# A change to a kernel

A Trainium2 kernel in raw Bass. Each change is traced through the code before it is run; then its result is given, and at the end why.

## The inputs

From the reference program:

~~~python
kernel_name = 'mk_decoder_preln_d1_seqx_r8_ae37d6'
~~~

The reference program's inputs, by name, type and shape:

~~~text
x: float32 [32, 64, 512]
ctx_4096: float32 [32, 64, 512]
L0_attn_qkv_w: float32 [12288, 512]
L0_attn_out_w: float32 [512, 4096]
L0_attn_gate_w: float32 [4096, 512]
L0_attn_norm_w: float32 [4096]
L0_xattn_Wq: float32 [64, 64]
L0_xattn_bq: float32 [64]
L0_xattn_Wk: float32 [64, 64]
L0_xattn_bk: float32 [64]
L0_xattn_Wv: float32 [64, 64]
L0_xattn_bv: float32 [64]
L0_ffn_identity: float32 [512, 512]
~~~

## The kernel

This version passes the check below. Parts that the changes do not touch are left out, as marked.

~~~python
from contextlib import ExitStack
import numpy as np
import concourse.bass as bass
from concourse import mybir
from concourse.alu_op_type import AluOpType as ALU
ACT = mybir.ActivationFunctionType
AX = mybir.AxisListType
F32 = mybir.dt.float32
F32R = mybir.dt.float32r
P = 128
B, SEQ, D = 32, 64, 512
TOKENS = B * SEQ
TILES = TOKENS // P
CH = D // P
HEADS, HD = 32, 128
HG = 2
GROUPS = HEADS // HG
TB = 4
BT = TOKENS // TB
TT = BT // P
EPS = 1e-5
LAYER_IDX, N_LAYERS = 1, 32
def decay_table():
    f = np.float32
    base = f(1.0 / 2.0 ** (8.0 / HEADS))
    factor = f(1.0 - LAYER_IDX / (N_LAYERS - 1 + 1e-5) + 1e-5)
    slope = (base ** (np.arange(HEADS, dtype=f) + f(1.0)) * factor).astype(np.float64)
    m = np.arange(P)[:, None, None]
    n = np.arange(P)[None, None, :]
    seen = (n >= m) & (n // SEQ == m // SEQ)
    return np.where(seen, np.exp(-slope[None, :, None] * np.maximum(n - m, 0)), 0.0).astype(f)
def decoder_layer(nc, x, ctx_in, w_qkv, w_gate, w_out, norm_w, decay, ident_in, wq_in, wk_in, wv_in, bq_in, bk_in,
                  bv_in, eye_in, out):
    with ExitStack() as both:
        def sb(stack, name, shape, dt=F32):
            return stack.enter_context(nc.sbuf_tensor(name, shape, dt))
        def sem(name):
            return both.enter_context(nc.semaphore(name))
        bank = both.enter_context(nc.psum_tensor("bank", [P, 8, 512], F32))
# ... lines 40 to 47 left out
def wait_apart(eng, sem, value, passed):
    eng.wait_ge(sem, value)
    eng.sem_inc(passed, 1)
def attention(nc, sb, sem, bank, attn_acc, sq_acc, ident, ones, x, w_qkv, w_gate, w_out, norm_w, decay, ident_in):
    with ExitStack() as own:
        xn_hi = sb(own, "xn_hi", [P, CH, TOKENS], F32R)
        xn_lo = sb(own, "xn_lo", [P, CH, TOKENS], F32R)
# ... lines 55 to 95 left out
        x_t = x.rearrange("b s d -> (b s) d").rearrange("(k t p) d -> k p t d", t=TT, p=P)
        with nc.Block() as block:
            @block.sync
            def _(sp):
                sp.dma_start(ident[:, :], ident_in).then_inc(const_landed, 16)
                for k in range(TB):
                    sp.dma_start(attn_acc[:, k * TT:(k + 1) * TT], x_t[k]).then_inc(x_landed[k], 16)
                sp.dma_start(raw[:, 0], w_qkv[0, 0]).then_inc(raw_landed[0], 16)
                sp.dma_start(raw[:, 1], w_qkv[0, 1]).then_inc(raw_landed[1], 16)
                sp.dma_start(normw[:, :], norm_w).then_inc(normw_landed, 16)
                sp.dma_start(decays[:, :, :], decay[:, 0:HG, :]).then_inc(decay_landed, 16)
                def rest_of_group(g):
                    sp.wait_ge(w_ready, g * 5 + (wq + 1))
                    sp.dma_start(raw[:, 0], w_qkv[g, 2]).then_inc(raw_landed[0], 16)
                    sp.wait_ge(w_ready, g * 5 + (wk + 1))
                    sp.dma_start(raw[:, 1], w_gate[g]).then_inc(raw_landed[1], 16)
                    sp.wait_ge(w_ready, g * 5 + (wv + 1))
                    sp.dma_start(raw[:, 0], w_out[g]).then_inc(raw_landed[0], 16)
                with nc.Fori(0, GROUPS - 1, engines=[sp.engine], hint_back_edge=True) as g:
                    rest_of_group(g)
                    sp.wait_ge(w_ready, g * 5 + (wo + 1))
                    sp.dma_start(raw[:, 0], w_qkv[g + 1, 0]).then_inc(raw_landed[0], 16)
                    sp.dma_start(raw[:, 1], w_qkv[g + 1, 1]).then_inc(raw_landed[1], 16)
                    sp.wait_ge(scores_ready, (g + 1) * (TB * HG))
                    sp.dma_start(decays[:, :, :], decay[:, bass.ds((g + 1) * HG, HG), :]).then_inc(decay_landed, 16)
                rest_of_group(GROUPS - 1)
            @block.gpsimd
            def _(pool):
                nc.gpsimd.memset(minus_half[:, :], -0.5).then_inc(consts_set, 1)
                nc.gpsimd.memset(ones[:, :], 1.0).then_inc(consts_set, 1)
                nc.gpsimd.memset(sq_acc[:, :], 0.0).then_inc(sq_made, HG)
                pool.wait_ge(consts_set, 2)
                for t in range(TILES):
                    pool.wait_ge(var_ready, t + 1)
                    nc.gpsimd.tensor_scalar(rstd[:, t % 2:t % 2 + 1], mv[:, t % 2, 1:2], EPS, None,
                                            ALU.add).then_inc(eps_added, 1)
                    pool.wait_ge(eps_added, t + 1)
                    nc.gpsimd.tensor_tensor(rstd[:, t % 2:t % 2 + 1], rstd[:, t % 2:t % 2 + 1], minus_half[:, :],
                                            ALU.pow).then_inc(rstd_ready, 1)
                pool.wait_ge(xn_ready, TILES)
                nc.gpsimd.memset(attn_acc[:, :, :], 0.0).then_inc(out_added, TT)
                def squares(g, tb, first=False):
                    for h in range(HG):
                        n = g * (TB * HG) + (tb * HG + h)
                        pool.wait_ge(attn_ready, n + 1)
                        pool.wait_ge(sq_made, n + HG)
                        if not (first and tb == 0 and h == 0):
                            pool.wait_ge(sq_added, n)
                        nc.gpsimd.tensor_tensor(sq[:, :], attn[:, h], attn[:, h], ALU.mult).then_inc(sq_made, 1)
                        pool.wait_ge(sq_made, n + HG + 1)
                        acc = sq_acc[:, tb * BT:(tb + 1) * BT]
                        nc.gpsimd.tensor_tensor(acc, acc, sq[:, :], ALU.add).then_inc(sq_added, 1)
                for tb in range(TB):
                    squares(0, tb, True)
                with nc.Fori(1, GROUPS, engines=[pool.engine], hint_back_edge=True) as g:
                    for tb in range(TB):
                        squares(g, tb)
            @block.scalar
            def _(act):
                def cut_hi(g, w):
                    ab, nth, per = ((0, (0, 0, 1, 0, 2)[w], 3) if w in (wq, wv, wo) else (1, (w - wk) // 2, 2))
                    act.wait_ge(raw_landed[ab], g * (16 * per) + 16 * (nth + 1))
                    if w == wo:
                        for h in range(HG):
                            i = nc.scalar.activation(w_hi[:, w, h * D:(h + 1) * D], raw[:, ab, h * D:(h + 1) * D],
                                                     ACT.Copy, scale=normw[:, bass.ds(g * HG + h, 1)])
                        i.then_inc(hi_cut, 1)
                    else:
                        nc.scalar.activation(w_hi[:, w], raw[:, ab], ACT.Copy).then_inc(hi_cut, 1)
                def sigmoids_qk(u):
                    for j in range(2 * HG):
                        act.wait_ge(qk_mm, u * (2 * HG) + (j + 1))
                        nc.scalar.activation(qk[:, j // HG, j % HG], bank[:, j], ACT.Sigmoid).then_inc(qk_sig, 1)
                def step(g, tb, last=False):
                    u = g * TB + tb
                    if tb == TB - 1 and not last:
                        act.wait_ge(v_mm, u * 2 + 1)
                        cut_hi(g + 1, wq)
                        cut_hi(g + 1, wk)
                    for j in range(2):
                        act.wait_ge(v_mm, u * 2 + (j + 1))
                        nc.scalar.activation(v[:, 2 * j:2 * j + 2], bank[:, j].rearrange("p (t n) -> p t n", t=2),
                                             ACT.Sigmoid).then_inc(v_sig, 1)
                    if tb == 0:
                        cut_hi(g, wo)
                    if tb == TB - 1 and not last:
                        cut_hi(g + 1, wv)
                    for h in range(HG):
                        act.wait_ge(g_mm, u * HG + (h + 1))
                        nc.scalar.activation(gate[:, h], bank[:, 4 + h], ACT.Sigmoid).then_inc(gate_ready, 1)
                    for h in range(HG):
                        act.wait_ge(pv_mm, u * HG + (h + 1))
                        act.wait_ge(sq_made, u * HG + (h + 1))
                        nc.scalar.activation(attn[:, h], bank[:, 6 + h], ACT.Copy).then_inc(attn_ready, 1)
                    if tb == TB - 1 and not last:
                        cut_hi(g + 1, wg)
                    for h in range(HG):
                        act.wait_ge(y_made, u * HG + (h + 1))
                        nc.scalar.activation(y_hi[:, h], gate[:, h], ACT.Copy).then_inc(y_hi_ready, 1)
                    if not (last and tb == TB - 1):
                        sigmoids_qk(u + 1)
                for t in range(TILES):
                    act.wait_ge(xn_turned, t + 1)
                    nc.scalar.activation(xn_hi[:, :, t * P:(t + 1) * P],
                                         bank[:, t % 4].rearrange("p (c n) -> p c n", c=CH),
                                         ACT.Copy).then_inc(xn_hi_ready, 1)
                    if t < 4:
                        cut_hi(0, t)
                act.wait_ge(normw_landed, 16)
                sigmoids_qk(0)
                with nc.Fori(0, GROUPS - 1, engines=[act.engine], hint_back_edge=True) as g:
                    for tb in range(TB):
                        step(g, tb)
                for tb in range(TB):
                    step(GROUPS - 1, tb, True)
            @block.vector
            def _(dve):
                def cut_lo(g, w):
                    ab = 0 if w in (wq, wv, wo) else 1
                    dve.wait_ge(hi_cut, g * 5 + (w + 1))
                    if w == wo:
                        for h in range(HG):
                            i = nc.vector.scalar_tensor_tensor(
                                out=w_lo[:, w, h * D:(h + 1) * D], in0=raw[:, ab, h * D:(h + 1) * D],
                                scalar=normw[:, bass.ds(g * HG + h, 1)],
                                in1=w_hi[:, w, h * D:(h + 1) * D].bitcast(F32), op0=ALU.mult, op1=ALU.subtract)
                    else:
                        i = nc.vector.tensor_tensor(w_lo[:, w], raw[:, ab], w_hi[:, w].bitcast(F32), ALU.subtract)
                    i.then_inc(w_ready, 1)
                def silus_qk(u):
                    for j in range(2 * HG):
                        dve.wait_ge(qk_sig, u * (2 * HG) + (j + 1))
                        o = qk[:, j // HG, j % HG]
                        nc.vector.tensor_tensor(o, bank[:, j], o, ALU.mult).then_inc(qk_ready, 1)
                def step(g, tb, last=False):
                    u = g * TB + tb
                    if tb == TB - 1 and not last:
# ... lines 233 to 265 left out
                def lo(t):
                    dve.wait_ge(xn_hi_ready, t + 1)
                    s = slice(t * P, (t + 1) * P)
                    nc.vector.tensor_tensor(xn_lo[:, :, s], bank[:, t % 4].rearrange("p (c n) -> p c n", c=CH),
                                            xn_hi[:, :, s].bitcast(F32), ALU.subtract).then_inc(xn_lo_ready, 1)
                def statistics(t):
                    if t % TT == 0:
                        dve.wait_ge(x_landed[t // TT], 16)
                    nc.vector.bn_stats(stats[:, t % 2], attn_acc[:, t]).then_inc(stats_done, 1)
                    dve.wait_ge(stats_done, t + 1)
                    nc.vector.bn_aggr(mv[:, t % 2], stats[:, t % 2]).then_inc(var_ready, 1)
# ... lines 277 to 290 left out
                silus_qk(0)
                with nc.Fori(0, GROUPS - 1, engines=[dve.engine], hint_back_edge=True) as g:
                    for tb in range(TB):
                        step(g, tb)
# ... lines 295 to 297 left out
            def _(pe):
                def weights(half, w, c, h):
                    return half[:, w, c * HG * HD + h * HD:c * HG * HD + (h + 1) * HD]
                def project(dst, w, h, tb, done):
                    s = slice(tb * BT, (tb + 1) * BT)
                    for c in range(CH):
                        hi = weights(w_hi, w, c, h)
                        nc.tensor.matmul(dst, hi, xn_hi[:, c, s], start=(c == 0), stop=False)
                        nc.tensor.matmul(dst, hi, xn_lo[:, c, s], start=False, stop=False)
                        i = nc.tensor.matmul(dst, weights(w_lo, w, c, h), xn_hi[:, c, s],
                                             start=False, stop=(c == CH - 1))
                    i.then_inc(done, 1)
                def project_qk(g, tb):
                    for j in range(2 * HG):
                        if tb == 0 and j % HG == 0:
                            pe.wait_ge(w_ready, g * 5 + (j // HG + 1))
                        project(bank[:, j], j // HG, j % HG, tb, qk_mm)
                def step(g, tb, last=False):
                    u = g * TB + tb
                    pe.wait_ge(qk_ready, u * (2 * HG) + 2)
                    if tb == 0:
                        pe.wait_ge(w_ready, g * 5 + wv + 1)
                    for i in range(TT):
                        dst = bank[:, i // 2, (i % 2) * HG * HD:(i % 2 + 1) * HG * HD]
                        s = slice(tb * BT + i * P, tb * BT + (i + 1) * P)
                        for c in range(CH):
                            m = slice(c * HG * HD, (c + 1) * HG * HD)
                            nc.tensor.matmul(dst, xn_hi[:, c, s], w_hi[:, wv, m], start=(c == 0), stop=False)
                            nc.tensor.matmul(dst, xn_hi[:, c, s], w_lo[:, wv, m], start=False, stop=False)
                            k = nc.tensor.matmul(dst, xn_lo[:, c, s], w_hi[:, wv, m], start=False, stop=(c == CH - 1))
                        if i % 2:
                            k.then_inc(v_mm, 1)
# ... lines 330 to 348 left out
                            k = nc.tensor.matmul(bank[:, 6 + h, s], v[:, i, h * HD:(h + 1) * HD], scores[:, h, s],
                                                 start=True, stop=True)
                        k.then_inc(pv_mm, 1)
                    if not (last and tb == TB - 1):
                        project_qk(g if tb < TB - 1 else g + 1, (tb + 1) % TB)
                    if tb == 0:
                        pe.wait_ge(w_ready, g * 5 + wo + 1)
                    pe.wait_ge(y_ready, u * HG + HG)
                    for i in range(TT):
                        s = slice(i * P, (i + 1) * P)
                        for h in range(HG):
                            m = slice(h * D, (h + 1) * D)
                            nc.tensor.matmul(bank[:, 4 + i], y_hi[:, h, s], w_hi[:, wo, m], start=(h == 0), stop=False)
                            nc.tensor.matmul(bank[:, 4 + i], y_hi[:, h, s], w_lo[:, wo, m], start=False, stop=False)
                            k = nc.tensor.matmul(bank[:, 4 + i], y_lo[:, h, s], w_hi[:, wo, m],
                                                 start=False, stop=(h == HG - 1))
                        k.then_inc(out_mm, 1)
                pe.wait_ge(const_landed, 16)
                for t in range(TILES):
                    pe.wait_ge(xn_ready, t + 1)
                    if t >= 4:
                        pe.wait_ge(xn_lo_ready, t - 3)
                    for c in range(CH):
                        s = slice(c * P, (c + 1) * P)
                        k = nc.tensor.transpose(bank[:, t % 4, s], xn[:, t % 2, s], ident[:, :])
                    k.then_inc(xn_turned, 1)
                pe.wait_ge(xn_lo_ready, TILES)
                project_qk(0, 0)
                with nc.Fori(0, GROUPS - 1, engines=[pe.engine], hint_back_edge=True) as g:
                    for tb in range(TB):
                        step(g, tb)
                for tb in range(TB):
                    step(GROUPS - 1, tb, True)
def cross_and_ffn(nc, sb, sem, bank, x1, sq_acc, ident, ones, x, ctx_in, wq_in, wk_in, wv_in, bq_in, bk_in, bv_in,
                  eye_in, out):
    with ExitStack() as own:
        xr = sb(own, "xr", [P, TILES, D])
        ms = sb(own, "ms", [P, TILES])
        rrms = sb(own, "rrms", [P, TILES])
        minus_half = sb(own, "minus_half2", [P, TILES])
        ctx = sb(own, "ctx", [P, 2, D])
        ctx_parts = sb(own, "ctx_parts", [P, 2, D], F32R)
        wqk = sb(own, "wqk", [P, 2, P])
        wqk_hi = sb(own, "wqk_hi", [P, 2, P], F32R)
        wqk_lo = sb(own, "wqk_lo", [P, 2, P], F32R)
        bqk = sb(own, "bqk", [P, 2])
        wv = sb(own, "wv", [P, P])
        bv = sb(own, "bv", [P, P])
        q_parts = sb(own, "q_parts", [P, 2, D], F32R)
        k_hi = sb(own, "k_hi", [P, 2, D], F32R)
        k_lo = sb(own, "k_lo", [P, 2, D], F32R)
        minus_max = sb(own, "minus_max", [P, 2, CH])
        row_sum = sb(own, "row_sum", [P, 2, CH])
        row_inv = sb(own, "row_inv", [P, 2, CH])
        prob = sb(own, "prob", [P, 2, CH, D])
        probT_hi = sb(own, "probT_hi", [P, 2, D], F32R)
        probT_lo = sb(own, "probT_lo", [P, 2, D], F32R)
        xn2 = sb(own, "xn2", [P, D])
        v32 = sb(own, "v32", [P, CH, 2, SEQ])
        v_hi = sb(own, "v_hi", [P, CH, 2, P], F32R)
        v_lo = sb(own, "v_lo", [P, CH, 2, P], F32R)
        xn3 = sb(own, "xn3", [P, D])
        xn3_hi = sb(own, "xn3_hi", [P, CH, P], F32R)
        xn3_lo = sb(own, "xn3_lo", [P, CH, P], F32R)
        eye = sb(own, "eye", [P, CH, D])
        eye_hi = sb(own, "eye_hi", [P, CH, D], F32R)
        eye_lo = sb(own, "eye_lo", [P, CH, D], F32R)
        stats = sb(own, "stats2", [P, 2, 6])
        mv = sb(own, "mv2", [P, 2, 2])
        rstd = sb(own, "rstd2", [P, 2])
        names = """summed ms_ready rrms_ready x1_ready consts_landed eye_landed consts_set wqk_hi_cut wqk_cut
            eye_hi_cut eye_cut ctx_hi_ready ctx_ready qk_mm qk_hi_ready qk_ready r_mm max_ready exp_ready inv_ready
            prob_pool prob_dve turned probT_hi_ready probT_ready pv_mm x2_ready ln2_stats ln2_var ln2_eps ln2_rstd xn2_ready
            v_mm v_made v_hi_ready v_ready ln3_stats ln3_var ln3_eps ln3_rstd xn3_ready xn3_turned xn3_hi_ready
            xn3T_ready ffn_mm out_ready stored""".split()
        S = {n: sem("b_" + n) for n in names}
        passed = sem("passed")
        x_back = [sem(f"x_back{i}") for i in range(TB)]
        ctx_landed = [sem(f"ctx_landed{i}") for i in range(2)]
        x_t = x.rearrange("b s d -> (b s) d").rearrange("(k t p) d -> k p t d", t=TT, p=P)
        out_t = out.rearrange("b s d -> (b s) d").rearrange("(t p) d -> t p d", p=P)
        PAIRS = TILES
        Q, K, OUT, MISC = 4, 5, 6, 7
        with nc.Block() as block:
            @block.sync
            def _(sp):
                def load_ctx(b, i):
                    for half in range(2):
                        sp.dma_start(ctx[half * SEQ:(half + 1) * SEQ, i], ctx_in[b]).then_inc(ctx_landed[i], 16)
                for i in range(2):
                    load_ctx(i, i)
                for dst, src in ((wqk[:, 0], wq_in), (wqk[:, 1], wk_in), (bqk[:, 0:1], bq_in), (bqk[:, 1:2], bk_in),
                                 (wv[:, :], wv_in), (bv[:, :], bv_in)):
                    sp.dma_start(dst, src).then_inc(S["consts_landed"], 16)
                for k in range(TB):
                    sp.dma_start(xr[:, k * TT:(k + 1) * TT], x_t[k]).then_inc(x_back[k], 16)
                sp.dma_start(eye[:, :, :], eye_in).then_inc(S["eye_landed"], 16)
                def store(t):
                    sp.wait_ge(S["out_ready"], t + 1)
                    sp.dma_start(out_t[t], x1[:, t]).then_inc(S["stored"], 16)
                def pair(t, first=False):
                    for i in range(2):
                        sp.wait_ge(S["ctx_ready"], t * 2 + (i + 1))
                        load_ctx(t * 2 + (2 + i), i)
                    if not first:
                        store(t - 1)
                pair(0, True)
                with nc.Fori(1, PAIRS - 1, engines=[sp.engine], hint_back_edge=True) as t:
                    pair(t)
                store(PAIRS - 2)
                store(PAIRS - 1)
                sp.wait_ge(S["stored"], 16 * PAIRS)
            @block.gpsimd
            def _(pool):
                nc.gpsimd.memset(minus_half[:, :], -0.5).then_inc(S["consts_set"], 1)
                nc.gpsimd.memset(v_hi[:, :, :, :].bitcast(F32), 0.0).then_inc(S["consts_set"], 1)
                nc.gpsimd.memset(v_lo[:, :, :, :].bitcast(F32), 0.0).then_inc(S["consts_set"], 1)
                pool.wait_ge(S["consts_set"], 3)
                def ctx_lo(b, i):
                    pool.wait_ge(S["ctx_hi_ready"], b + 1)
                    lo = slice(SEQ, P)
                    nc.gpsimd.tensor_tensor(ctx_parts[lo, i], ctx[lo, i], ctx_parts[lo, i].bitcast(F32),
                                            ALU.subtract).then_inc(S["ctx_ready"], 1)
                    pool.wait_ge(S["ctx_ready"], b + 1)
                def inv_root(n, k, t):
                    wait_apart(pool, S[f"ln{n}_var"], t + 1, passed)
                    nc.gpsimd.tensor_scalar(rstd[:, k:k + 1], mv[:, k, 1:2], EPS, None,
                                            ALU.add).then_inc(S[f"ln{n}_eps"], 1)
                    pool.wait_ge(S[f"ln{n}_eps"], t + 1)
                    nc.gpsimd.tensor_tensor(rstd[:, k:k + 1], rstd[:, k:k + 1], minus_half[:, 0:1],
                                            ALU.pow).then_inc(S[f"ln{n}_rstd"], 1)
                def normalise(b, i):
                    for j in range(3):
                        wait_apart(pool, S["inv_ready"], b * CH + (j + 1), passed)
                        nc.gpsimd.tensor_scalar(prob[:, i, j], prob[:, i, j], row_inv[:, i, j:j + 1], None,
                                                ALU.mult).then_inc(S["prob_pool"], 1)
                def pair(t, first=False, last=False):
                    for i in range(2):
                        if not last:
                            pool.wait_ge(*((S["ln2_rstd"], t + 2) if i else (S["prob_pool"], t * 6 + 3)))
                            ctx_lo(t * 2 + (i + 2), i)
                        if not (last and i == 1):
                            normalise(t * 2 + (i + 1), 1 - i)
                        if i == 0 and not first:
                            inv_root(3, 1, t - 1)
                        if i == 0 and not last:
                            inv_root(2, 0, t + 1)
                ctx_lo(0, 0)
                ctx_lo(1, 1)
                pool.wait_ge(S["ms_ready"], 1)
                nc.gpsimd.tensor_tensor(rrms[:, :], ms[:, :], minus_half[:, :], ALU.pow).then_inc(S["rrms_ready"], 1)
                inv_root(2, 0, 0)
                normalise(0, 0)
                pair(0, first=True)
                with nc.Fori(1, PAIRS - 1, engines=[pool.engine], hint_back_edge=True) as t:
                    pair(t)
                pair(PAIRS - 1, last=True)
                inv_root(3, 1, PAIRS - 1)
            @block.scalar
            def _(act):
                def ctx_hi(b, i, nth):
                    act.wait_ge(ctx_landed[i], nth * 32)
                    nc.scalar.activation(ctx_parts[:, i], ctx[:, i], ACT.Copy).then_inc(S["ctx_hi_ready"], 1)
                def qk_hi(b, i):
                    for j, dst in enumerate((q_parts, k_hi)):
                        act.wait_ge(S["qk_mm"], b * 2 + (j + 1))
                        nc.scalar.activation(dst[:, i], bank[:, Q + j], ACT.Identity,
                                             bias=bqk[:, j:j + 1]).then_inc(S["qk_hi_ready"], 1)
                def exps(b, i, j):
                    act.wait_ge(S["max_ready"], b * CH + (j + 1))
                    nc.scalar.activation(prob[:, i, j], bank[:, j % 2], ACT.Exp, bias=minus_max[:, i, j:j + 1],
                                         accum_out=row_sum[:, i, j:j + 1]).then_inc(S["exp_ready"], 1)
                def turned_hi(b, j):
                    act.wait_ge(S["turned"], b * CH + (j + 1))
                    nc.scalar.activation(probT_hi[:, j % 2], bank[:, 2 + j % 2], ACT.Copy)\
                        .then_inc(S["probT_hi_ready"], 1)
                def v_high(t, first):
                    act.wait_ge(S["v_made"], t + 1)
                    if not first:
                        act.wait_ge(S["pv_mm"], t)
                    nc.scalar.activation(v_hi[:, :, :, 0:SEQ], v32[:, :, :, :], ACT.Copy).then_inc(S["v_hi_ready"], 1)
                def xn3_high(t):
                    act.wait_ge(S["xn3_turned"], t + 1)
                    nc.scalar.activation(xn3_hi[:, :, :], bank[:, MISC].rearrange("p (c n) -> p c n", c=CH),
                                         ACT.Copy).then_inc(S["xn3_hi_ready"], 1)
                def pair(t, first=False, last=False):
                    for i in range(2):
                        b = t * 2 + i
                        more = not (last and i == 1)
                        if not last:
                            ctx_hi(b + 2, i, t + 2)
                        turned_hi(b, 0)
                        if more:
                            exps(b + 1, 1 - i, 1)
                        if i == 0:
                            v_high(t, first)
                        if i == 1 and not first:
                            xn3_high(t - 1)
                        turned_hi(b, 1)
                        if more:
                            exps(b + 1, 1 - i, 2)
                        turned_hi(b, 2)
                        if not last:
                            qk_hi(b + 2, i)
                        if more:
                            exps(b + 1, 1 - i, 3)
                        turned_hi(b, 3)
                        if not last:
                            exps(b + 2, i, 0)
                act.wait_ge(S["consts_landed"], 16 * 6)
                nc.scalar.activation(wqk_hi[:, :, :], wqk[:, :, :], ACT.Copy).then_inc(S["wqk_hi_cut"], 1)
                ctx_hi(0, 0, 1)
                ctx_hi(1, 1, 1)
                qk_hi(0, 0)
                for j in range(CH):
                    exps(0, 0, j)
                qk_hi(1, 1)
                exps(1, 1, 0)
                act.wait_ge(S["consts_set"], 3)
                act.wait_ge(S["eye_landed"], 16)
                nc.scalar.activation(eye_hi[:, :, :], eye[:, :, :], ACT.Copy).then_inc(S["eye_hi_cut"], 1)
                pair(0, first=True)
                with nc.Fori(1, PAIRS - 1, engines=[act.engine], hint_back_edge=True) as t:
                    pair(t)
                pair(PAIRS - 1, last=True)
                xn3_high(PAIRS - 1)
            @block.vector
            def _(dve):
                def qk_lo(b, i):
                    lo = slice(SEQ, P)
                    dve.wait_ge(S["qk_hi_ready"], b * 2 + 1)
                    nc.vector.scalar_tensor_tensor(out=q_parts[lo, i], in0=bank[lo, Q], scalar=bqk[lo, 0:1],
                                                   in1=q_parts[lo, i].bitcast(F32), op0=ALU.add,
                                                   op1=ALU.subtract).then_inc(S["qk_ready"], 1)
                    dve.wait_ge(S["qk_hi_ready"], b * 2 + 2)
                    nc.vector.scalar_tensor_tensor(out=k_lo[:, i], in0=bank[:, K], scalar=bqk[:, 1:2],
                                                   in1=k_hi[:, i].bitcast(F32), op0=ALU.add,
                                                   op1=ALU.subtract).then_inc(S["qk_ready"], 1)
                def row_max(b, i, j):
                    dve.wait_ge(S["r_mm"], b * CH + (j + 1))
                    nc.vector.tensor_reduce(minus_max[:, i, j:j + 1], bank[:, j % 2], AX.X, ALU.max,
                                            negate=True).then_inc(S["max_ready"], 1)
                def inverse(b, i, j):
                    dve.wait_ge(S["exp_ready"], b * CH + (j + 1))
                    nc.vector.reciprocal(row_inv[:, i, j:j + 1], row_sum[:, i, j:j + 1]).then_inc(S["inv_ready"], 1)
                def normalise(b, i):
                    dve.wait_ge(S["inv_ready"], b * CH + CH)
                    nc.vector.tensor_scalar(prob[:, i, 3], prob[:, i, 3], row_inv[:, i, 3:4], None,
                                            ALU.mult).then_inc(S["prob_dve"], 1)
                def turned_lo(b, j):
                    dve.wait_ge(S["probT_hi_ready"], b * CH + (j + 1))
                    nc.vector.tensor_tensor(probT_lo[:, j % 2], bank[:, 2 + j % 2], probT_hi[:, j % 2].bitcast(F32),
                                            ALU.subtract).then_inc(S["probT_ready"], 1)
                def make_x1(t):
                    nc.vector.scalar_tensor_tensor(out=x1[:, t], in0=x1[:, t], scalar=rrms[:, bass.ds(t, 1)],
                                                   in1=xr[:, t], op0=ALU.mult, op1=ALU.add)\
                        .then_inc(S["x1_ready"], 1)
                    wait_apart(dve, S["x1_ready"], t + 1, passed)
                def layernorm(n, k, t):
                    nc.vector.bn_stats(stats[:, k], x1[:, t]).then_inc(S[f"ln{n}_stats"], 1)
                    wait_apart(dve, S[f"ln{n}_stats"], t + 1, passed)
                    nc.vector.bn_aggr(mv[:, k], stats[:, k]).then_inc(S[f"ln{n}_var"], 1)
                def normed(n, k, t, dst):
                    dve.wait_ge(S[f"ln{n}_rstd"], t + 1)
                    nc.vector.tensor_scalar(dst[:, :], x1[:, t], mv[:, k, 0:1], rstd[:, k:k + 1], ALU.subtract,
                                            ALU.mult).then_inc(S[f"xn{n}_ready"], 1)
                def make_v(t):
                    dve.wait_ge(S["v_mm"], t + 1)
                    nc.vector.tensor_tensor(v32[:, :, :, :].rearrange("p c b o -> p c (b o)"),
                                            bank[:, MISC].rearrange("p (c n) -> p c n", c=CH),
                                            bv[:, :].rearrange("p (a n) -> p a n", a=1).broadcast_to([P, CH, P]),
                                            ALU.add).then_inc(S["v_made"], 1)
                def xn3_low(t):
                    dve.wait_ge(S["xn3_hi_ready"], t + 1)
                    nc.vector.tensor_tensor(xn3_lo[:, :, :], bank[:, MISC].rearrange("p (c n) -> p c n", c=CH),
                                            xn3_hi[:, :, :].bitcast(F32), ALU.subtract).then_inc(S["xn3T_ready"], 1)
                def add_cross(t):
                    dve.wait_ge(S["pv_mm"], t + 1)
                    nc.vector.tensor_tensor(x1[:, t], x1[:, t], bank[:, OUT], ALU.add).then_inc(S["x2_ready"], 1)
                    wait_apart(dve, S["x2_ready"], t + 1, passed)
                def add_ffn(t):
                    dve.wait_ge(S["ffn_mm"], t + 1)
                    nc.vector.tensor_tensor(x1[:, t], x1[:, t], bank[:, MISC], ALU.add).then_inc(S["out_ready"], 1)
                def v_low(t):
                    dve.wait_ge(S["v_hi_ready"], t + 1)
                    nc.vector.tensor_tensor(v_lo[:, :, :, 0:SEQ], v32[:, :, :, :],
                                            v_hi[:, :, :, 0:SEQ].bitcast(F32), ALU.subtract).then_inc(S["v_ready"], 1)
                def pair(t, first=False, last=False):
                    for i in range(2):
                        b = t * 2 + i
                        more = not (last and i == 1)
                        if more:
                            inverse(b + 1, 1 - i, 0)
                            row_max(b + 1, 1 - i, 1)
                        turned_lo(b, 0)
                        if i == 0 and not first:
                            add_cross(t - 1)
                        if i == 1 and not first:
                            xn3_low(t - 1)
                        if more:
                            inverse(b + 1, 1 - i, 1)
                            row_max(b + 1, 1 - i, 2)
                        if i == 0:
                            v_low(t)
                        turned_lo(b, 1)
                        if i == 0 and not first:
                            layernorm(3, 1, t - 1)
                        if i == 1 and not last:
                            normed(2, 0, t + 1, xn2)
                        if more:
                            inverse(b + 1, 1 - i, 2)
                        if not last:
                            qk_lo(b + 2, i)
                        if more:
                            row_max(b + 1, 1 - i, 3)
                        turned_lo(b, 2)
                        if i == 0 and not first:
                            normed(3, 1, t - 1, xn3)
                        if i == 0 and not last:
                            make_x1(t + 1)
                        if i == 1 and not first:
                            add_ffn(t - 1)
                        if more:
                            inverse(b + 1, 1 - i, 3)
                            normalise(b + 1, 1 - i)
                        if not last:
                            row_max(b + 2, i, 0)
                        turned_lo(b, 3)
                        if i == 0 and not last:
                            layernorm(2, 0, t + 1)
                    if not last:
                        make_v(t + 1)
# ... lines 681 to 701 left out
                nc.vector.tensor_tensor(eye_lo[:, :, :], eye[:, :, :], eye_hi[:, :, :].bitcast(F32),
                                        ALU.subtract).then_inc(S["eye_cut"], 1)
                pair(0, first=True)
                with nc.Fori(1, PAIRS - 1, engines=[dve.engine], hint_back_edge=True) as t:
                    pair(t)
                pair(PAIRS - 1, last=True)
                add_cross(PAIRS - 1)
                layernorm(3, 1, PAIRS - 1)
                normed(3, 1, PAIRS - 1, xn3)
                xn3_low(PAIRS - 1)
                add_ffn(PAIRS - 1)
            @block.tensor
            def _(pe):
                def project(b, i):
                    pe.wait_ge(S["ctx_ready"], b + 1)
                    for j in range(2):
                        nc.tensor.matmul(bank[:, Q + j], wqk_hi[:, j], ctx_parts[:, i], start=True, stop=False)
                        nc.tensor.matmul(bank[:, Q + j], wqk_lo[:, j], ctx_parts[:, i], start=False,
                                         stop=True).then_inc(S["qk_mm"], 1)
                def cross_scores(b, i, j, begun=True):
                    if begun:
                        pe.wait_ge(S["exp_ready"], b * CH + (j - 1))
                    if j == 0:
                        pe.wait_ge(S["qk_ready"], b * 2 + 2)
                    q = q_parts[:, i, j * P:(j + 1) * P]
                    nc.tensor.matmul(bank[:, j % 2], q, k_hi[:, i], start=True, stop=False)
                    nc.tensor.matmul(bank[:, j % 2], q, k_lo[:, i], start=False, stop=True).then_inc(S["r_mm"], 1)
                def turn(b, i, j):
                    if j == 0:
                        pe.wait_ge(S["prob_pool"], b * 3 + 3)
                        pe.wait_ge(S["prob_dve"], b + 1)
                    for k in range(CH):
                        m = nc.tensor.transpose(bank[:, 2 + j % 2, k * P:(k + 1) * P],
                                                prob[:, i, k, j * P:(j + 1) * P], ident[:, :])
                    m.then_inc(S["turned"], 1)
                def weigh(b, i, j):
                    pe.wait_ge(S["probT_ready"], b * CH + (j + 1))
                    cols = slice(i * SEQ, i * SEQ + P)
                    vh = v_hi[:, j].rearrange("p b o -> p (b o)")[:, cols]
                    vl = v_lo[:, j].rearrange("p b o -> p (b o)")[:, cols]
                    nc.tensor.matmul(bank[:, OUT], vh, probT_hi[:, j % 2], start=(i == 0 and j == 0), stop=False)
                    nc.tensor.matmul(bank[:, OUT], vh, probT_lo[:, j % 2], start=False, stop=False)
                    m = nc.tensor.matmul(bank[:, OUT], vl, probT_hi[:, j % 2], start=False,
                                         stop=(i == 1 and j == CH - 1))
                    if i == 1 and j == CH - 1:
                        m.then_inc(S["pv_mm"], 1)
                def values(t, first=False):
                    pe.wait_ge(S["xn2_ready"], t + 1)
                    if not first:
                        pe.wait_ge(S["out_ready"], t - 1)
                    for c in range(CH):
                        m = nc.tensor.matmul(bank[:, MISC, c * P:(c + 1) * P], xn2[:, c * P:(c + 1) * P], wv[:, :],
                                             start=True, stop=True)
                    m.then_inc(S["v_mm"], 1)
                def turn_xn3(t):
                    pe.wait_ge(S["xn3_ready"], t + 1)
                    for c in range(CH):
                        s = slice(c * P, (c + 1) * P)
                        m = nc.tensor.transpose(bank[:, MISC, s], xn3[:, s], ident[:, :])
                    m.then_inc(S["xn3_turned"], 1)
                def ffn(t):
                    pe.wait_ge(S["xn3T_ready"], t + 1)
                    for c in range(CH):
                        nc.tensor.matmul(bank[:, MISC], xn3_hi[:, c], eye_hi[:, c], start=(c == 0), stop=False)
                        nc.tensor.matmul(bank[:, MISC], xn3_hi[:, c], eye_lo[:, c], start=False, stop=False)
                        m = nc.tensor.matmul(bank[:, MISC], xn3_lo[:, c], eye_hi[:, c], start=False,
                                             stop=(c == CH - 1))
                    m.then_inc(S["ffn_mm"], 1)
                def pair(t, first=False, last=False):
                    for i in range(2):
                        b = t * 2 + i
                        more = not (last and i == 1)
                        for j in range(CH):
                            turn(b, i, j)
                            if j < CH - 1 and more:
                                cross_scores(b + 1, 1 - i, j + 1)
                            if j == CH - 1 and not last:
                                cross_scores(b + 2, i, 0)
                            if j == 1 and not last:
                                project(b + 2, i)
                            if (i, j) == (0, 3) and not first:
                                turn_xn3(t - 1)
                            if (i, j) == (1, 2) and not first:
                                ffn(t - 1)
                            if (i, j) == (1, 3) and not last:
                                values(t + 1, first)
                            if (i, j) == (0, 1):
                                pe.wait_ge(S["v_ready"], t + 1)
                                if not first:
                                    pe.wait_ge(S["x2_ready"], t)
                            if j:
                                weigh(b, i, j - 1)
                            elif not (first and i == 0):
                                weigh(b - 1, 1 - i, CH - 1)
                for t in range(TILES):
# ... lines 797 to 807 left out
                pe.wait_ge(S["eye_cut"], 1)
                pair(0, first=True)
                with nc.Fori(1, PAIRS - 1, engines=[pe.engine], hint_back_edge=True) as t:
                    pair(t)
                pair(PAIRS - 1, last=True)
                weigh(2 * PAIRS - 1, 1, CH - 1)
                turn_xn3(PAIRS - 1)
                ffn(PAIRS - 1)
def kernel(x, ctx_4096, L0_attn_qkv_w, L0_attn_out_w, L0_attn_gate_w, L0_attn_norm_w, L0_xattn_Wq, L0_xattn_bq,
           L0_xattn_Wk, L0_xattn_bk, L0_xattn_Wv, L0_xattn_bv, L0_ffn_identity):
    import concourse.bacc as bacc
    from concourse.bass_utils import run_bass_kernel_spmd
    def rows(w):
        w = w.reshape(GROUPS, HG, HD, CH, P).transpose(0, 4, 3, 1, 2)
        return np.ascontiguousarray(w.reshape(GROUPS, P, CH * HG * HD))
# ... lines 823 to 834 left out
    twice = lambda w: np.tile(np.asarray(w).T, (2, 2))
    column = lambda v: np.ascontiguousarray(np.tile(np.asarray(v), 2)[:, None])
    wv = np.zeros((P, P), np.float32)
    wv[:SEQ, :SEQ] = wv[SEQ:, SEQ:] = np.asarray(L0_xattn_Wv).T
    arrays |= {
        "wq_in": twice(L0_xattn_Wq), "wk_in": twice(L0_xattn_Wk), "wv_in": wv,
        "bq_in": column(L0_xattn_bq), "bk_in": column(L0_xattn_bk),
        "bv_in": np.tile(np.asarray(L0_xattn_bv), (P, 2)),
        "eye_in": np.ascontiguousarray(np.asarray(L0_ffn_identity).T.reshape(CH, P, D).transpose(1, 0, 2)),
    }
    nc = bacc.Bacc("TRN2", target_bir_lowering=False, num_devices=1)
    args = {n: nc.dram_tensor(n, a.shape, mybir.dt.from_np(a.dtype), kind="ExternalInput").ap()
            for n, a in arrays.items()}
    out = nc.dram_tensor("out", (B, SEQ, D), F32, kind="ExternalOutput").ap()
# ... lines 849 to 852 left out
~~~

## The check

Each version is built for the chip and then run in the instruction-level simulator with its race detector on. The run must end, and the outputs must be finite and agree with the reference within bounds. A version can fail by a data race, a semaphore race, a deadlock, NaN or inf, wrong values, a read of memory that it has not written, or a refusal by the build. The simulator fills memory that was never written with NaN and refuses most reads of bytes that still belong to an earlier tile.

## Change 1, to the kernel above

~~~diff
--- before.py
+++ after.py
@@ -482,13 +482,13 @@
                         wait_apart(pool, S["inv_ready"], b * CH + (j + 1), passed)
                         nc.gpsimd.tensor_scalar(prob[:, i, j], prob[:, i, j], row_inv[:, i, j:j + 1], None,
                                                 ALU.mult).then_inc(S["prob_pool"], 1)
-                def pair(t, first=False, last=False):
+                def pair(t, first=False, last=False, ctx_left=True):
                     for i in range(2):
-                        if not last:
-                            pool.wait_ge(*((S["ln2_rstd"], t + 2) if i else (S["prob_pool"], t * 6 + 3)))
-                            ctx_lo(t * 2 + (i + 2), i)
                         if not (last and i == 1):
                             normalise(t * 2 + (i + 1), 1 - i)
+                        if i == 0 and not last or i == 1 and ctx_left:
+                            pool.wait_ge(S["prob_pool"], t * 6 + (3 * i + 6))
+                            ctx_lo(t * 2 + (i + 3), 1 - i)
                         if i == 0 and not first:
                             inv_root(3, 1, t - 1)
                         if i == 0 and not last:
@@ -499,10 +499,13 @@
                 nc.gpsimd.tensor_tensor(rrms[:, :], ms[:, :], minus_half[:, :], ALU.pow).then_inc(S["rrms_ready"], 1)
                 inv_root(2, 0, 0)
                 normalise(0, 0)
+                pool.wait_ge(S["prob_pool"], 3)
+                ctx_lo(2, 0)
                 pair(0, first=True)
-                with nc.Fori(1, PAIRS - 1, engines=[pool.engine], hint_back_edge=True) as t:
+                with nc.Fori(1, PAIRS - 2, engines=[pool.engine], hint_back_edge=True) as t:
                     pair(t)
-                pair(PAIRS - 1, last=True)
+                pair(PAIRS - 2, ctx_left=False)
+                pair(PAIRS - 1, last=True, ctx_left=False)
                 inv_root(3, 1, PAIRS - 1)
             @block.scalar
             def _(act):
@@ -531,15 +534,15 @@
                     act.wait_ge(S["xn3_turned"], t + 1)
                     nc.scalar.activation(xn3_hi[:, :, :], bank[:, MISC].rearrange("p (c n) -> p c n", c=CH),
                                          ACT.Copy).then_inc(S["xn3_hi_ready"], 1)
-                def pair(t, first=False, last=False):
+                def pair(t, first=False, last=False, ctx_left=True):
                     for i in range(2):
                         b = t * 2 + i
                         more = not (last and i == 1)
-                        if not last:
-                            ctx_hi(b + 2, i, t + 2)
                         turned_hi(b, 0)
                         if more:
                             exps(b + 1, 1 - i, 1)
+                        if i == 0 and not last or i == 1 and ctx_left:
+                            ctx_hi(b + 3, 1 - i, t + (2 + i))
                         if i == 0:
                             v_high(t, first)
                         if i == 1 and not first:
@@ -564,13 +567,15 @@
                     exps(0, 0, j)
                 qk_hi(1, 1)
                 exps(1, 1, 0)
+                ctx_hi(2, 0, 2)
                 act.wait_ge(S["consts_set"], 3)
                 act.wait_ge(S["eye_landed"], 16)
                 nc.scalar.activation(eye_hi[:, :, :], eye[:, :, :], ACT.Copy).then_inc(S["eye_hi_cut"], 1)
                 pair(0, first=True)
-                with nc.Fori(1, PAIRS - 1, engines=[act.engine], hint_back_edge=True) as t:
+                with nc.Fori(1, PAIRS - 2, engines=[act.engine], hint_back_edge=True) as t:
                     pair(t)
-                pair(PAIRS - 1, last=True)
+                pair(PAIRS - 2, ctx_left=False)
+                pair(PAIRS - 1, last=True, ctx_left=False)
                 xn3_high(PAIRS - 1)
             @block.vector
             def _(dve):
~~~

### Trace

1. The diff, hunk by hunk.
- Pool `pair`: gains `ctx_left=True`. The leading `ctx_lo(t * 2 + (i + 2), i)` goes, with its waits on `ln2_rstd` (i=1) and `prob_pool` (i=0). After `normalise`, `ctx_lo(t * 2 + (i + 3), 1 - i)` appears behind `prob_pool >= t*6 + 3i + 6`. Touches `ctx_parts`, `ctx`, `ctx_hi_ready`, `ctx_ready`.
- Pool prologue and loop: adds `ctx_lo(2, 0)` behind `prob_pool >= 3`. The loop ends at `PAIRS - 2` and the last two pairs are peeled.
- Scalar `pair`: `ctx_hi(b + 2, i, t + 2)` at the head becomes `ctx_hi(b + 3, 1 - i, t + (2 + i))` after `exps(b + 1, 1 - i, 1)`. Touches `ctx_parts`, `ctx`, `ctx_landed`, `ctx_hi_ready`.
- Scalar prologue and loop: adds `ctx_hi(2, 0, 2)` after `exps(1, 1, 0)`, with the same peeling.
- The sync, vector and tensor streams of `cross_and_ffn` are unchanged.

2. Are the batch, slot and count arguments consistent? TILES = 2048/128 = 16, so PAIRS = 16 and there are 32 batches. The prologue cuts batch 2, slot 0, `nth` 2, so 64: batches 0 and 2 add 32 each to `ctx_landed[0]`. Pair 0: i=0 gives batch 3, slot 1, `nth` 2; i=1 gives batch 4, slot 0, `nth` 3, so 96 after batches 0, 2, 4. A middle pair, t=7: batch 17, slot 1, `nth` 9; batch 18, slot 0, `nth` 10. Pair 14 with `ctx_left=False`: only batch 31, slot 1, `nth` 16. Pair 15: none. Batches 2 to 31 occur once each, in order, on both engines, so the arguments agree.

3. Are the `prob_pool` numbers right? `normalise` adds 3. `normalise(0, 0)` leaves 3, matching the prologue wait. In pair t the value is 6t+6 after i=0 and 6t+9 after i=1. The wait `t * 6 + (3 * i + 6)` gives exactly these; at t=0, i=1 it is 9. Every increment involved is from an earlier Pool instruction, so this wait cannot block for good.

4. Can `ctx_hi` overwrite a slot still read by TensorE? In half b it writes slot 1-i, which last held batch b+1, read by `project(b + 1, 1 - i)`. ScalarE has already passed `act.wait_ge(S["qk_mm"], b * 2 + (j + 1))` for batch b+1, j=1, inside `qk_hi` in the previous half (for the first half, `qk_hi(1, 1)` in the prologue). That count is put on the last projection matmul, so the reads are over. For `ctx_hi(2, 0, 2)`, `qk_hi(0, 0)` closes it in the same way.

5. Can the reload of `ctx` overtake a reader? The load on SP waits `S["ctx_ready"], t * 2 + (i + 1)`, raised by `ctx_lo` of batch 2t+i, which itself waited `ctx_hi_ready`. Both readers of the old slot are done. TensorE reads `ctx_parts` after `ctx_ready >= b + 1`, so the in-place lower half is complete too. No overlap arises.

6. The removed Pool wait on `ln2_rstd, t + 2`: did it guard anything of `ctx_lo`? The reader of the `ctx_parts` slot is `project`, and the write now follows `ctx_hi_ready`, which follows `qk_mm` (step 4). The `rstd` chain keeps its own `wait_apart` on `ln2_var`. Neither of these loses its order here.

7. Does data arrive early enough for the cut that moved forward half a pair? SP in order:
- `pair(0, True)`: waits `ctx_ready` 1, loads batch 2; waits 2, loads batch 3; no store.
- `pair(1)`: waits 3, loads batch 4; waits 4, loads batch 5; then `store(0)`, whose first line is `sp.wait_ge(S["out_ready"], t + 1)`, so `out_ready >= 1`.
- `pair(2)`: waits 5, loads batch 6.
Batch 4, wanted by ScalarE in pair 0, i=1, lies ahead of any store. It needs `ctx_ready` 3, from `ctx_lo(2, 0)` in the Pool prologue. Pair 0 goes through.

8. Pair 1 on ScalarE. At i=0, b=2, it cuts batch 5; SP loads that after `ctx_ready` 4, from `ctx_lo(3, 1)` in Pool pair 0. That closes. At i=1, b=3, the order is `turned_hi(3, 0)`, `exps(4, 0, 1)`, `ctx_hi(6, 0, 4)`, then `xn3_high(0)`, `turned_hi(3, 1)`, `exps(4, 0, 2)`, `turned_hi(3, 2)`. The `ctx_hi` wait is `ctx_landed[0] >= 128`, which only batches 0, 2, 4 and 6 together give. Batch 6 therefore has to be loaded, and SP issues it only after `store(0)` has passed `out_ready >= 1`.

9. Who raises `out_ready` to 1? Only `add_ffn(0)` on VectorE, in pair 1, i=1 (`if i == 1 and not first: add_ffn(t - 1)`). Before it in that half stands `xn3_low(0)`, with `dve.wait_ge(S["xn3_hi_ready"], t + 1)`, so `xn3_hi_ready >= 1`. That comes from `xn3_high(0)` on ScalarE, which is behind the blocked `ctx_hi(6, 0, 4)`. Further on stand `turned_lo(3, 1)` and `turned_lo(3, 2)`, needing `turned_hi` calls also behind the block. `add_ffn(0)` also waits `ffn_mm >= 1`, and `ffn(0)` on TensorE waits `xn3T_ready`, raised by that same `xn3_low(0)`.

10. Does any route escape the ring? The Trainium skill's architecture overview says each engine has its own instruction stream and they synchronise only through semaphores. ScalarE's later `xn3_high(0)` cannot be taken ahead of its wait, since the PSUM page gives its queue as strict FIFO. SP's load of batch 6 sits in program order after `store(0)`'s explicit wait. The ring is: ScalarE waits for batch 6, SP waits for `out_ready`, VectorE waits for `xn3_hi_ready`, ScalarE raises it later. No increment from elsewhere feeds any of these.

11. Did the earlier version have the same ring? There `ctx_hi` in pair t took at most batch 2t+3, loaded in SP `pair(t)`, behind `store(t - 2)`, which needs `add_ffn(t - 2)` of VectorE pair t-1. That is one pair back and independent of later ScalarE work in pair t. The new batch 2t+4 lies behind `store(t - 1)`, in the same half as its consumer's dependents. The difference is real, and arises first at t=1.

12. Remaining places: the peeled pairs 14 and 15 cut no batch beyond 31, matching SP's last load at t=14; they are never reached. The left-out lines of the vector and tensor prologues lie ahead of pair 0 and do not reorder SP.

13. Forecast: the memory accesses stay ordered and the counts match, but the ring in pair 1, second half, closes on every schedule. The run should stop with ScalarE at `ctx_landed[0] >= 128`, SP at `out_ready >= 1` and VectorE at `xn3_hi_ready >= 1`. A hang is expected before any value could be compared.

Verdict before the run: it deadlocks (chance of passing: 3 in 100).

### Result

The version deadlocked.

~~~text
DeadlockException: Deadlock detected!
simulate(): machine quiescent with 45 timeline(s) still parked — deadlock:
  core 0 I-2978: parked on SemWait { wait: SyncWait { sync_type: semaphore, id: 158, ant_name: Some("b_inv_ready"), wait_mode: sem_ge_reg, wait_value: None, wait_reg: Some("Pool_tmp_2975") }, receive_overhead_ns: 8 }
  core 0 I-3207: parked on SemWait { wait: SyncWait { sync_type: semaphore, id: 191, ant_name: Some("ctx_landed0"), wait_mode: sem_ge_reg, wait_value: None, wait_reg: Some("Activation_tmp_3204") }, receive_overhead_ns: 8 }
  core 0 I-3569: parked on SemWait { wait: SyncWait { sync_type: semaphore, id: 181, ant_name: Some("b_xn3_hi_ready"), wait_mode: sem_ge_reg, wait_value: None, wait_reg: Some("DVE_DVE___fori_3445_i_snap_3449") }, receive_overhead_ns: 7 }
  core 0 I-3993: parked on SemWait { wait: SyncWait { sync_type: semaphore, id: 182, ant_name: Some("b_xn3T_ready"), wait_mode: sem_ge_reg, wait_value: None, wait_reg: Some("PE_PE___fori_3837_i_snap_3841") }, receive_overhead_ns: 29 }
[cut]
~~~

## Trying a fix

Steps 8 to 10 found it. ScalarE's I-3207 on `ctx_landed0` is the wait for 128 in `ctx_hi(6, 0, 4)`; SP holds batch 6 behind `store(0)`; VectorE's I-3569 on `b_xn3_hi_ready` is `xn3_low(0)`. The message is cut before any SP line.

~~~diff
--- before.py
+++ after.py
@@ -452,8 +452,10 @@
                         load_ctx(t * 2 + (2 + i), i)
                     if not first:
-                        store(t - 1)
+                        store(t - 2)
                 pair(0, True)
-                with nc.Fori(1, PAIRS - 1, engines=[sp.engine], hint_back_edge=True) as t:
+                pair(1, True)
+                with nc.Fori(2, PAIRS - 1, engines=[sp.engine], hint_back_edge=True) as t:
                     pair(t)
+                store(PAIRS - 3)
                 store(PAIRS - 2)
                 store(PAIRS - 1)
~~~

Batch 2t+4, cut in pair t, now lies behind `store(t - 2)`, whose `add_ffn(t - 2)` runs in VectorE pair t-1 and needs no later cut. Peeling `pair(1, True)` avoids a store of -1. The loop stores 0 to 12 and the tail 13 to 15, so `stored` still reaches 256. No other code waits for a store. The remaining risk is a race hidden behind the hang: the new `ctx_lo` waits still follow all three `prob_pool` increments, so it looks small. Chance of passing: 90 in 100.

The patched version passed the check.

The run confirms that the ring is gone and that no race, further deadlock or wrong value stood behind it; the patched version was not run on a chip. The patch cures the fault and adds no wait. The earlier cut stays whole; from `store(0)` to `store(12)`, each store comes behind two more loads in SP's order, and `store(13)` to `store(15)` keep their places. Another cure would load batch 2 before `pair(0, True)` and keep each pair's loads one batch ahead of `store(t - 1)`.

## Why change 1 failed

An engine's stream cannot pass its own wait, so waits that form a ring never end. The code shows the waits, and the Trainium skill's overview page synchronises the engines' separate streams only by semaphores, so a chip would hang as well.

Before the change, pair t cut at most batch 2t+3, whose load lay behind `store(t - 2)`. That store needs only `add_ffn(t - 2)`, in the previous VectorE pair.

The trace in hindsight. Steps 7 to 10 decided it, and they hold: the SP order, the count of 128 for batch 6, and the path from `out_ready` back to `xn3_high(0)`.

The first message bears out the semaphores on which ScalarE and VectorE stop and leaves SP's wait to the code. Its waits compare with registers, so it prints neither the counts nor the trip. The slot in `ctx_landed0` fixes the second half of a loop pair, and the trip comes from the arithmetic.

Steps 4 to 6, on the order of the accesses, are borne out in the simulator by the patched version, which keeps those lines and passes with the race detector on.

To carry over. When a consumer of a load is moved earlier, list everything the loading queue issues before that load, and check that no store or wait there depends on work the consumer's engine does after the moved wait.
